# A change to a kernel

A Trainium2 kernel in raw Bass. Each change is traced through the code before it is run; then its result is given, and at the end why.

## The inputs

From the reference program:

~~~python
kernel_name = 'mk_lm_tower_d1_tok_ids1024_r4_413bc0'
~~~

The reference program's inputs, by name, type and shape:

~~~text
x: int32 [8, 512]
L0_tok_embed_table: float32 [500, 256]
L0_tok_conv_w: float32 [256, 1, 31]
L0_tok_conv_b: float32 [256]
L0_attn_w_qkv: float32 [256, 3072]
L0_attn_w_out: float32 [1024, 256]
L0_attn_b_out: float32 [256]
L0_ffn_router_w: float32 [8, 256]
L0_ffn_w1: float32 [256, 3072]
L0_ffn_w2: float32 [3072, 256]
~~~

## The kernel

This version passes the check below. Parts that the changes do not touch are left out, as marked.

~~~python
from contextlib import ExitStack
import concourse.bass as bass
from concourse import mybir
F32 = mybir.dt.float32
F32R = mybir.dt.float32r
BF16 = mybir.dt.bfloat16
I32 = mybir.dt.int32
U32 = mybir.dt.uint32
ALU = mybir.AluOpType
ACT = mybir.ActivationFunctionType
AX = mybir.AxisListType.X
P = 128
BATCHES, SEQ, DIM = 8, 512, 256
TOKENS = BATCHES * SEQ
# ... lines 15 to 18 left out
SCALE = DH ** -0.5
EPS = 1e-5
BLK = 32
CG = P // BLK
NBLK = SEQ // BLK
GROUPS = DIM // CG
SETS = GROUPS // 4
WIN = 2 * BLK
WPAD = 96
KC = DIM // P
TT = SEQ // P
PAIRS = INNER // P
COLS = P // TT
EXPERTS = 8
NARROW_W, MAXW = 256, 512
WIDTHS = [NARROW_W] * 4 + [MAXW] * 4
NARROW = sum(w == NARROW_W for w in WIDTHS)
WIDE = EXPERTS - NARROW
FC = MAXW // P
TOPK = 2
QROWS = TOKENS + P
FILLER_ROW = EXPERTS * QROWS
ROW = DIM + 2
# ... lines 42 to 47 stand in the diff
class Batch:
    def __init__(self, n, par, half):
        self.n, self.par, self.half = n, par, half
    def nth(self, per, k):
        return self.n * per + k
    def is_first(self, count):
        return isinstance(self.n, int) and self.n < count
# ... lines 55 to 60 stand in the diff
        self.upto = sbuf("upto", [P, EXPERTS, EXPERTS])
        self.end = sbuf("end", [P, EXPERTS])
        self.end_i = sbuf("end_i", [P, EXPERTS], I32)
        self.tile_no = sbuf("tile_no", [1, TABLE])
        self.expert_of = sbuf("expert_of", [1, TABLE], I32)
        self.row_of = sbuf("row_of", [1, TABLE], I32)
        self.apart = sbuf("apart", [1, TABLE], I32)
        self.consts, self.filler_ready, self.ends_ready, self.filled, self.chain, self.ready = (sem(n) for n in (
            "table_consts", "filler_ready", "ends_ready", "filled", "table_chain", "table_ready"))
def wait_apart(engine, sem, value, passed):
    engine.wait_ge(sem, value)
    engine.sem_inc(passed, 1)
def unless_none(fn):
    def part(b, *args):
        if b is not None:
            fn(b, *args)
    return part
def on_all(vector):
    return vector.partition_broadcast(P)
def tower(nc, x, embeddings, conv_w, conv_b, w_qkv, w_out, b_out, router_w, w1, w2, out):
    top = ExitStack()
    with top:
        bank = [top.enter_context(nc.psum_tensor(f"bank{i}", [P, 512], F32)) for i in range(8)]
        def sem(name):
            return top.enter_context(nc.semaphore(name))
        def sbuf(stack, name, shape, dt=F32):
# ... lines 87 to 93 stand in the diff
        store = sbuf(top, "store", [P, 3, TOTAL_W])
        table = Dispatch(lambda *args: sbuf(top, *args), sem)
        w1_first = sbuf(top, "w1_first", [P, 2, EXPERTS * MAXW], F32R)
        wqk_hi, wqk_lo = (w1_first[:, n].rearrange("p (k n) -> p k n", k=KC) for n in range(2))
        with ExitStack() as early:
            second_half = sbuf(early, "second_half", [P, 2 * EXPERTS * MAXW])[:]
        w1_second = sbuf(top, "w1_second", [P, 2, EXPERTS * MAXW], F32R)
        w1_parts = (w1_first, w1_second)
        w1_hi_ready, w1_lo_ready, w1_zero = (sem(n) for n in ("w1_hi_ready", "w1_lo_ready", "w1_zero"))
        h_stored = [sem(f"h_stored{n}") for n in range(3)]
        raw_in = [sem(f"raw_in{n}") for n in range(4)]
        with ExitStack() as attn_ctx:
            wv_t = sbuf(attn_ctx, "wv_t", [P, PAIRS, DIM])
            wo = sbuf(attn_ctx, "wo", [P, PAIRS, DIM])
            bo_all = sbuf(attn_ctx, "bo_all", [P, DIM])
            with ExitStack() as conv_ctx:
                convolve(nc, conv_ctx, sem, bank, ident, x, embeddings, conv_w, conv_b, w_qkv, w_out, b_out,
                         taps_d, h_d, store, h_stored, second_half, wqk_hi, wqk_lo, wv_t, wo, bo_all)
            with ExitStack() as ctx:
                attend(nc, ctx, sem, bank, ident, base, base0, router_w, w1, w2, h_d, store, h_stored, raw_in,
                       table, queue_d, out, second_half, wqk_hi, wqk_lo, wv_t, wo, bo_all,
                       w1_parts, w1_hi_ready, w1_lo_ready, w1_zero)
        with ExitStack() as ctx:
            experts(nc, ctx, sem, bank, ident, store, raw_in, table, queue_d, out, w1_parts, w1_lo_ready, w1_zero)
def convolve(nc, ctx, sem, bank, ident, x, embeddings, conv_w, conv_b, w_qkv, w_out, b_out,
             taps_d, h_d, store, h_stored, second_half, wqk_hi, wqk_lo, wv_t, wo, bo_all):
    def sbuf(name, shape, dt=F32):
        return ctx.enter_context(nc.sbuf_tensor(name, shape, dt))
    ids = sbuf("ids", [P, BLK], I32)
    rows = second_half.rearrange("p (i c) -> p i c", c=DIM)
# ... lines 124 to 135 left out
    ids_in, taps_in, bias_in, wqk_in, wv_in, wo_in = (sem(n) for n in (
        "ids_in", "taps_in", "bias_in", "wqk_in", "wv_in", "wo_in"))
    taps_out, windows_sp, windows_act, gathered = (sem(n) for n in (
        "taps_out", "windows_sp", "windows_act", "gathered"))
    padded_zero, padded_ready, ident_zero, ident_ready, masks_ready = (sem(n) for n in (
        "padded_zero", "padded_ready", "ident_zero", "ident_ready", "masks_ready"))
    rows_turned, turned_ready, banded_ready, conv_done, conv_added = (sem(n) for n in (
        "rows_turned", "turned_ready", "banded_ready", "conv_done", "conv_added"))
    wqk_hi_ready, wqk_lo_ready, wv_turned, wv_copied = (sem(n) for n in (
# ... lines 145 to 149 left out
    with nc.Block() as block:
        @block.sync
        def _(sp):
# ... lines 153 to 171 left out
        def _(pool):
            nc.gpsimd.memset(ident[:], 0.0).then_inc(ident_zero, 1)
            pool.wait_ge(ident_zero, 1)
            nc.gpsimd.affine_select(out=ident[:], in_=ident[:], compare_op=ALU.not_equal, fill=1.0, base=0,
                                    pattern=[[-1, P]], channel_multiplier=1).then_inc(ident_ready, 1)
            pool.wait_ge(ids_in, 16)
            for i in range(BLK):
                pool.indirect_dma_start(out=rows[:, i, :], out_offset=None, in_=embeddings,
                                        in_offset=bass.IndirectOffsetOnAxis(ap=ids[:, i:i + 1].bitcast(U32), axis=0)
# ... lines 181 to 186 left out
        def _(act):
# ... lines 188 to 208 left out
        def _(dve):
# ... lines 210 to 214 left out
            nc.vector.tensor_reduce(same_ch[:], ident[:].rearrange("p (i c) -> p c i", c=CG), AX, ALU.add
                                    ).then_inc(masks_ready, 1)
            nc.vector.tensor_reduce(tail_rows[:], ident[:, 0:CG * PAD], AX, ALU.add).then_inc(masks_ready, 1)
            nc.vector.tensor_reduce(head_rows[:], ident[:, CG * PAD:P], AX, ALU.add).then_inc(masks_ready, 1)
# ... lines 219 to 227 left out
            def add_bias(s):
# ... lines 229 to 233 left out
                bias = cb_all[:].rearrange("p (c g) -> p g c", c=CG)[:, 4 * s:4 * s + 4].unsqueeze(2
                    ).to_broadcast([P, 4, BLK, CG])
                nc.vector.tensor_tensor(dst, src, bias, ALU.add).then_inc(conv_added, 1)
# ... lines 237 to 247 left out
        def _(pe):
            def turn(s):
# ... lines 250 to 253 left out
                for g in range(4):
                    last = nc.tensor.transpose(bank[s % 4][:, P * g:P * g + P],
                                               rows.rearrange("p i (c g) -> p g (i c)", c=CG)[:, 4 * s + g],
# ... lines 257 to 280 left out
            turn(0)
            turn(1)
            for s in range(SETS):
                if s + 2 < SETS:
                    turn(s + 2)
# ... lines 286 to 293 left out
def store_h(sp, h_d, store, b):
    rows = store[b::BATCHES].rearrange("p a n -> p (a n)")[:, 0:BLK * DIM]
    return sp.dma_start(h_d.rearrange("(b s o) c -> s b (o c)", b=BATCHES, o=BLK)[:, b], rows)
# ... lines 297 to 309 left out
def attend(nc, ctx, sem, bank, ident, base, base0, router_w, w1, w2, h_d, store, h_stored, raw_in,
           table, queue_d, out, second_half, wqk_hi, wqk_lo, wv_t, wo, bo_all,
           w1_parts, w1_hi_ready, w1_lo_ready, w1_zero):
    def sbuf(name, shape, dt=F32):
        return ctx.enter_context(nc.sbuf_tensor(name, shape, dt))
# ... lines 315 to 343 left out
    row = sbuf("row", [P, TT, TOPK, ROW])
# ... lines 345 to 348 left out
    best_at = sbuf("best_at", [P, TT, 8], U32)
    best_atf = sbuf("best_atf", [P, TOPK, TT])
    top_sum = sbuf("top_sum", [P, TT])
    which = sbuf("which", [P, TOPK * TT, EXPERTS])
    counted = sbuf("counted", [P, TT * EXPERTS], BF16)
    place = sbuf("place", [P, TT, EXPERTS])
    placed = sbuf("placed", [P, TOPK * TT, EXPERTS])
    slotf = sbuf("slotf", [P, TOPK * TT])
    slot = sbuf("slot", [P, TOPK * TT], U32)
    before = sbuf("before", [P, P], BF16)
# ... lines 359 to 361 left out
    loaded = [sem(f"loaded{i}") for i in range(2)]
    stored = [sem(f"stored{i}") for i in range(2)]
    consts_pool, rw_in, rw_turned, rw_copied = (
        sem(n) for n in ("consts_pool", "rw_in", "rw_turned", "rw_copied"))
    ln_chain, stats_ready, var_ready, rstd_ready, xn_ready = (
        sem(n) for n in ("ln_chain", "stats_ready", "var_ready", "rstd_ready", "xn_ready"))
    res_ready, qk_psum, xt_hi_ready, xt_lo_ready, q_chain = (
        sem(n) for n in ("res_ready", "qk_psum", "xt_hi_ready", "xt_lo_ready", "q_chain"))
    q_shifted, q_exp_ready, q_inv_ready, q_ready, k_max_ready = (
        sem(n) for n in ("q_shifted", "q_exp_ready", "q_inv_ready", "q_ready", "k_max_ready"))
    k_exp_ready, k_psum, k_ready, tail_chain, tail_psum = (
        sem(n) for n in ("k_exp_ready", "k_psum", "k_ready", "tail_chain", "tail_psum"))
    ctx_ready, g_ready, m_hi_ready, m_lo_ready, res_added = (
        sem(n) for n in ("ctx_ready", "g_ready", "m_hi_ready", "m_lo_ready", "res_added"))
    stats2_ready, var2_ready, rstd2_ready, row_ready, x2t_ready = (
        sem(n) for n in ("stats2_ready", "var2_ready", "rstd2_ready", "row_ready", "x2t_ready"))
    prob_exp_ready, counted_ready, rank_psum, slots_ready, queued = (
        sem(n) for n in ("prob_exp_ready", "counted_ready", "rank_psum", "slots_ready", "queued"))
    route_chain, logits_psum, logits_ready, dve_passed, pool_passed = (
        sem(n) for n in ("route_chain", "logits_psum", "logits_ready", "dve_passed", "pool_passed"))
# ... lines 382 to 389 left out
    def steps(engine, step):
# ... lines 391 to 394 left out
        with engine.Fori(1, BATCHES // 2) as i:
# ... lines 396 to 400 left out
    with nc.Block() as block:
        @block.sync
        def _(sp):
            sp.dma_start(rw, router_w).then_inc(rw_in, 16)
            @unless_none
            def load(b):
                if not (b.is_first(2)):
                    sp.wait_ge(xn_ready, b.nth(1, -1))
                    sp.wait_ge(res_ready, b.nth(1, -1))
                if b.is_first(3):
                    sp.wait_ge(h_stored[b.n], 16 if b.n < 2 else 16 * (BATCHES - 2))
                first = b.n * SEQ if isinstance(b.n, int) else (b.n % BATCHES) * SEQ
                sp.dma_start(h_in[:, b.par], h_d[bass.ds(first, SEQ), :].rearrange("(t p) c -> p t c", p=P)
                             ).then_inc(loaded[b.par], 16)
                if b.is_first(2) and b.n == 1:
                    for later in range(2, BATCHES):
                        store_h(sp, h_d, store, later).then_inc(h_stored[2], 16)
                if b.is_first(3) and b.n == 2:
                    for n in range(3):
                        sp.dma_start(raw_place(store, n), raw_piece((w1, w2), n)).then_inc(raw_in[n], 16)
            @unless_none
            def store_h2(b):
                sp.wait_ge(res_added, b.nth(2, 2))
                sp.dma_start(out[bass.ds(b.n * SEQ, SEQ), :].rearrange("(t p) c -> p t c", p=P), res[:, b.par]
                             ).then_inc(stored[b.par], 16)
            def step(b, prev, nxt, old):
                load(nxt)
                store_h2(prev)
# ... lines 429 to 437 stand in the diff
                sp.dma_start(queue_d[bass.ds(at, P), :], table.filler[:]).then_inc(table.filled, 16)
            for s in stored:
                sp.wait_ge(s, 16 * BATCHES // 2)
        @block.gpsimd
        def _(pool):
            nc.gpsimd.memset(minus_half[:], -0.5).then_inc(consts_pool, 1)
            nc.gpsimd.memset(before[:], 1.0).then_inc(consts_pool, 1)
            nc.gpsimd.memset(every[:], 1.0).then_inc(consts_pool, 1)
            nc.gpsimd.memset(context[:], 0.0).then_inc(consts_pool, 1)
            nc.gpsimd.iota(expert_no[:, 0:WIDE], [[1, WIDE]], base=NARROW, channel_multiplier=0,
                           allow_small_or_imprecise_dtypes=True).then_inc(consts_pool, 1)
            nc.gpsimd.iota(expert_no[:, WIDE:], [[1, NARROW]], base=0, channel_multiplier=0,
                           allow_small_or_imprecise_dtypes=True).then_inc(consts_pool, 1)
            nc.gpsimd.iota(base0[:], [[QROWS, EXPERTS]], base=0, channel_multiplier=0,
                           allow_small_or_imprecise_dtypes=True).then_inc(consts_pool, 1)
            nc.gpsimd.iota(base[:], [[QROWS, EXPERTS]], base=0, channel_multiplier=0,
                           allow_small_or_imprecise_dtypes=True).then_inc(consts_pool, 1)
            nc.gpsimd.iota(token_no[:], [[P, TT]], base=0, channel_multiplier=1,
                           allow_small_or_imprecise_dtypes=True).then_inc(consts_pool, 1)
            nc.gpsimd.memset(table.filler[:], 0.0).then_inc(table.consts, 1)
            nc.gpsimd.memset(table.upto[:], 1.0).then_inc(table.consts, 1)
            nc.gpsimd.iota(table.tile_no[:], [[1, TABLE]], base=0, channel_multiplier=0,
                           allow_small_or_imprecise_dtypes=True).then_inc(table.consts, 1)
            pool.wait_ge(table.consts, 3)
            nc.gpsimd.affine_select(out=table.upto[:], in_=table.upto[:], compare_op=ALU.is_ge, fill=0.0, base=0,
# ... lines 463 to 468 stand in the diff
                                    pattern=[[1, P]], channel_multiplier=-1).then_inc(consts_pool, 1)
            @unless_none
            def residual(b):
                pool.wait_ge(loaded[b.par], (b.half + 1) * 16)
                if not (b.is_first(2)):
                    pool.wait_ge(stored[b.par], b.half * 16)
                    pool.wait_ge(row_ready, b.nth(1, -1))
                nc.gpsimd.tensor_tensor(res[:, b.par], h_in[:, b.par],
                                        bo_all[:].unsqueeze(1).to_broadcast([P, TT, DIM]), ALU.add
                                        ).then_inc(res_ready, 1)
            def root(b, mv, ve, r, ready, mid, done):
                wait_apart(pool, ready, b.nth(1, 1), pool_passed)
                nc.gpsimd.tensor_scalar(ve[:], mv[:, :, 1], EPS, None, ALU.add).then_inc(mid, 1)
                pool.wait_ge(mid, b.nth(1, 1))
                nc.gpsimd.tensor_tensor(r[:], ve[:], minus_half[:], ALU.pow).then_inc(done, 1)
            @unless_none
            def root1(b):
                root(b, mean_var, var_eps, rstd, stats_ready, var_ready, rstd_ready)
            @unless_none
            def root2(b):
                root(b, mean_var2, var_eps2, rstd2, stats2_ready, var2_ready, rstd2_ready)
            @unless_none
            def q_norm(b, u):
                pool.wait_ge(q_inv_ready, b.nth(Q_UNITS, u + 1))
                v = q[:, b.par, u // 2, 512 * (u % 2):512 * (u % 2) + 512].rearrange("p (h d) -> p h d", d=DH)
                nc.gpsimd.tensor_tensor(v, v, q_inv[:, b.par, u].unsqueeze(2).to_broadcast([P, 8, DH]), ALU.mult
                                        ).then_inc(q_ready, 1)
            @unless_none
            def enqueue(b):
                wait_apart(pool, slots_ready, b.nth(1, 1), pool_passed)
                for c in range(TOPK):
                    for t in range(TT):
                        pool.indirect_dma_start(
                            out=queue_d, in_=row[:, t, c, :], in_offset=None,
                            out_offset=bass.IndirectOffsetOnAxis(ap=slot[:, TT * c + t:TT * c + t + 1], axis=0)
# ... lines 504 to 513 left out
            def step(b, prev, nxt, old):
                enqueue(old)
                if b is None:
# ... lines 517 to 529 left out
            pool.wait_ge(queued, 16 * TOPK * TT * BATCHES)
        @block.scalar
        def _(act):
# ... lines 533 to 582 left out
            def step(b, prev, nxt, old):
# ... lines 584 to 595 left out
                if b is None:
# ... lines 597 to 623 left out
        def _(dve):
# ... lines 625 to 630 left out
            def link(ins, chain, b, per, n, apart=False):
                ins.then_inc(chain, 1)
                if apart:
# ... lines 634 to 637 left out
            def ln_stats(b):
# ... lines 639 to 641 left out
                link(last, ln_chain, b, LN_LINKS, 1, apart=True)
# ... lines 643 to 660 left out
            def q_shift(b, u):
# ... lines 662 to 666 left out
                nc.vector.tensor_tensor(v, src, q_max[:, u % 2].unsqueeze(2).to_broadcast([P, 8, DH]), ALU.subtract
                                        ).then_inc(q_shifted, 1)
            @unless_none
            def q_total(b, u):
                dve.wait_ge(q_exp_ready, b.nth(Q_UNITS, u + 1))
                v = q[:, b.par, u // 2, 512 * (u % 2):512 * (u % 2) + 512].rearrange("p (h d) -> p h d", d=DH)
                link(nc.vector.tensor_reduce(q_sum[:, u % 2], v, AX, ALU.add), q_chain, b, Q_LINKS,
# ... lines 674 to 683 left out
            def context_take(b, n):
# ... lines 685 to 688 left out
                for half in range(2):
                    r = slice(DH * half, DH * half + DH)
                    src = tail_bank(n)[r, 0:4 * DH].rearrange("p (a d) -> p a d", a=4)
                    last = nc.vector.tensor_tensor(context[r, 4 * n:4 * n + 4, r], src,
                                                   k_inv[r, 4 * n:4 * n + 4].unsqueeze(2).to_broadcast([DH, 4, DH]),
# ... lines 694 to 701 left out
            def add_attention(b):
                dve.wait_ge(res_ready, b.nth(1, 1))
                for n in range(2):
                    dve.wait_ge(tail_psum, b.nth(TAIL_USES, 8 + n))
                    r = res[:, b.par, 2 * n:2 * n + 2]
                    nc.vector.tensor_tensor(r, tail_bank(7 + n)[:].rearrange("p (t c) -> p t c", t=2), r, ALU.add
                                            ).then_inc(res_added, 1)
            @unless_none
            def ln2_stats(b):
# ... lines 711 to 713 left out
                link(last, tail_chain, b, TAIL_LINKS, 2, apart=True)
# ... lines 715 to 718 left out
            def ln2_apply(b):
                dve.wait_ge(rstd2_ready, b.nth(1, 1))
                if not (b.is_first(1)):
                    dve.wait_ge(queued, b.nth(16 * TOPK * TT, 0))
                for t in range(TT):
                    last = nc.vector.tensor_scalar(row[:, t, :, 0:DIM],
                                                   res[:, b.par, t].unsqueeze(1).to_broadcast([P, TOPK, DIM]),
# ... lines 726 to 728 left out
            def route_best(b):
                n = [0]
                def then(ins, apart=False):
                    n[0] += 1
                    link(ins, route_chain, b, ROUTE_LINKS, n[0], apart)
                dve.wait_ge(prob_exp_ready, b.nth(1, 1))
                then(nc.vector.tensor_scalar(prob[:], prob[:], 1.0, None, ALU.add))
                then(nc.vector.reciprocal(prob[:], prob[:]), apart=True)
                for t in range(TT):
                    last = nc.vector.max(best[:, t], prob[:, t])
                then(last, apart=True)
# ... lines 740 to 742 left out
                then(nc.vector.tensor_copy(best_atf[:], best_at[:, :, 0:TOPK].rearrange("p t c -> p c t")))
                full = [P, TOPK * TT, EXPERTS]
                then(nc.vector.tensor_tensor(
                    which[:], expert_no[:].unsqueeze(1).to_broadcast(full),
                    best_atf[:].rearrange("p c t -> p (c t)").unsqueeze(2).to_broadcast(full), ALU.is_equal))
                nc.vector.tensor_tensor(counted[:].rearrange("p (t e) -> p t e", t=TT), which[:, 0:TT],
                                        which[:, TT:2 * TT], ALU.add).then_inc(counted_ready, 1)
                assert n[0] == BEST_LINKS, n[0]
            @unless_none
            def route_slots(b):
                n = [BEST_LINKS]
                def then(ins, apart=False):
                    n[0] += 1
                    link(ins, route_chain, b, ROUTE_LINKS, n[0], apart)
                then(nc.vector.tensor_tensor(top_sum[:], best[:, :, 0], best[:, :, 1], ALU.add))
                then(nc.vector.tensor_scalar(top_sum[:], top_sum[:], 1e-20, None, ALU.add))
                then(nc.vector.reciprocal(top_sum[:], top_sum[:]))
                nc.vector.tensor_tensor(row[:, :, :, DIM], best[:, :, 0:TOPK],
                                        top_sum[:].unsqueeze(2).to_broadcast([P, TT, TOPK]), ALU.mult)
                then(nc.vector.tensor_copy(row[:].bitcast(I32)[:, :, :, DIM + 1],
                                           token_no[:].unsqueeze(2).to_broadcast([P, TT, TOPK])))
                then(nc.vector.tensor_scalar(token_no[:], token_no[:], float(SEQ), None, ALU.add))
                dve.wait_ge(rank_psum, b.nth(1, 1))
                rank = tail_bank(11)[:, P:P + (TT + 1) * EXPERTS].rearrange("p (t e) -> p t e", e=EXPERTS)
                then(nc.vector.tensor_tensor(place[:], rank[:, 0:TT], base[:].unsqueeze(1).to_broadcast(
                    [P, TT, EXPERTS]), ALU.add))
                then(nc.vector.tensor_tensor(base[:], rank[:, TT], base[:], ALU.add))
                for c in range(TOPK):
# ... lines 771 to 773 left out
                then(nc.vector.tensor_reduce(slotf[:], placed[:], AX, ALU.add))
# ... lines 775 to 777 left out
            def w1_low(last, kk):
                dve.wait_ge(w1_hi_ready, kk + 1)
                hi, lo = (piece(store, kk, w1_parts[kk][:, part]) for part in range(2))
                for (src, high), (_, dst) in zip(hi, lo):
                    done = nc.vector.tensor_tensor(dst, src, high.bitcast(F32), ALU.subtract)
                done.then_inc(w1_lo_ready, 1)
            def step(b, prev, nxt, old):
# ... lines 785 to 793 left out
                if b is None:
# ... lines 795 to 810 left out
                add_attention(prev)
                ln2_stats(prev)
                k_max(b, 2)
                k_max(b, 3)
                ln2_apply(prev)
                if b is None:
                    w1_low(prev, 1)
                k_max(b, 4)
                k_max(b, 5)
                ln_apply(nxt)
                k_max(b, 6)
                k_max(b, 7)
                xt_low(nxt, 0)
                xt_low(nxt, 1)
            steps(dve, step)
            n = [0]
            def chained(ins):
                n[0] += 1
                ins.then_inc(table.chain, 1)
                dve.wait_ge(table.chain, n[0])
            space, at = x2_t[:].rearrange("p k n -> p (k n)"), [0]
            def taken(rows, n):
                at[0] += n
# ... lines 834 to 840 stand in the diff
            chained(nc.vector.tensor_copy(table.count_i[:], table.count[:]))
            nc.vector.tensor_scalar(table.count_i[:], table.count_i[:], 7, None, ALU.logical_shift_right
                                    ).then_inc(table.ends_ready, 1)
            dve.wait_ge(table.ends_ready, 1)
            chained(nc.vector.tensor_copy(table.tiles[:], table.count_i[:]))
            dve.wait_ge(table.consts, 4)
            chained(nc.vector.tensor_tensor(upto_tiles, table.upto[:], table.tiles[:].unsqueeze(1).to_broadcast(
                [P, EXPERTS, EXPERTS]), ALU.mult))
            chained(nc.vector.tensor_reduce(table.end[:], upto_tiles, AX, ALU.add))
            full = [1, TABLE, EXPERTS]
            chained(nc.vector.tensor_tensor(passed, table.end[0:1].unsqueeze(1).to_broadcast(full),
                                         table.tile_no[:].unsqueeze(2).to_broadcast(full), ALU.is_le))
            chained(nc.vector.tensor_reduce(expert_f, passed, AX, ALU.add))
            chained(nc.vector.tensor_tensor(passed, passed, table.tiles[0:1].unsqueeze(1).to_broadcast(full),
                                            ALU.mult))
            chained(nc.vector.tensor_reduce(start_f, passed, AX, ALU.add))
            chained(nc.vector.tensor_tensor(start_f, table.tile_no[:], start_f, ALU.subtract))
# ... lines 858 to 868 stand in the diff
        @block.tensor
        def _(pe):
            pe.wait_ge(rw_in, 16)
            for kk in range(KC):
                last = nc.tensor.transpose(bank[0][:, EXPERTS * kk:EXPERTS * kk + EXPERTS], rw[:, P * kk:P * kk + P],
                                           ident[0:EXPERTS, 0:EXPERTS])
            last.then_inc(rw_turned, 1)
            pe.wait_ge(rw_copied, 2)
            pe.wait_ge(consts_pool, 10)
            def first(b):
                return b.is_first(1)
            def qk_free(b, use):
                prev = use - 3
                if prev < 0:
                    if first(b):
                        return
                    pe.wait_ge(k_exp_ready, b.nth(PAIRS, prev + 1))
                elif prev < 2:
                    pe.wait_ge(xt_lo_ready, b.nth(KC, prev + 1))
                elif prev < 2 + Q_UNITS:
                    pe.wait_ge(q_shifted, b.nth(Q_UNITS, prev - 1))
                else:
                    pe.wait_ge(k_exp_ready, b.nth(PAIRS, prev - 9))
# ... lines 892 to 1009 left out
            def ranks(b):
                pe.wait_ge(counted_ready, b.nth(1, 1))
                for t in range(TT + 1):
                    o = tail_bank(11)[:, P + EXPERTS * t:P + EXPERTS * t + EXPERTS]
                    terms = [(every, s) for s in range(t)] + [(before, t)] * (t < TT)
# ... lines 1015 to 1045 left out
                k_unit(b, 5)
                k_turn(b, 3)
                x2_turn(prev)
                k_unit(b, 6)
                k_turn(b, 4)
                k_unit(b, 7)
                xt(nxt, 0)
                xt(nxt, 1)
                k_turn(b, 5)
                router(prev)
                k_turn(b, 6)
                k_turn(b, 7)
            steps(pe, step)
def experts(nc, ctx, sem, bank, ident, store, raw_in, table, queue_d, out, w1_parts, w1_lo_ready, w1_zero):
    def sbuf(name, shape, dt=F32):
        return ctx.enter_context(nc.sbuf_tensor(name, shape, dt))
    w2_hi = sbuf("w2_hi", [P, EXPERTS * FC, DIM], F32R)
    w2_lo = sbuf("w2_lo", [P, EXPERTS * FC, DIM], F32R)
    rows = sbuf("queue_rows", [P, SLOTS, ROW])
    x_hi = sbuf("x_hi", [P, 2, DIM], F32R)
    x_lo = sbuf("x_lo", [P, 2, DIM], F32R)
    relu = sbuf("relu", [P, 2, MAXW])
    act_w = sbuf("act_w", [P, 2, MAXW])
# ... lines 1069 to 1081 stand in the diff
    def need(engine, s, value):
        if not isinstance(value, int) or value > 0:
            engine.wait_ge(s, value)
    def all_turns(engine, step):
        def of_turn(turn):
            first = engine.value_load(table.expert_of[0:1, bass.ds(turn * SLOTS, 1)], min_val=0,
                                      max_val=EXPERTS - 1)
            with engine.If(first < WIDE):
                for u in range(SLOTS):
                    step(turn, u, MAXW)
            with engine.Else():
                for u in range(SLOTS):
                    step(turn, u, NARROW_W)
        of_turn(0)
        with engine.Fori(1, TILES // SLOTS) as i:
            of_turn(i)
    with nc.Block() as block:
# ... lines 1099 to 1117 stand in the diff
                nc.gpsimd.memset(a[:, :, NARROW_W:MAXW], 0.0).then_inc(halves_zero, 1)
# ... lines 1119 to 1147 stand in the diff
        def _(act):
            def w2_high(n):
                act.wait_ge(raw_in[n], 16)
                for src, dst in piece(store, n, w2_hi):
                    last = nc.scalar.activation(dst, src, ACT.Copy)
                last.then_inc(w2_hi_ready, 1)
            def x_high(j, u):
                need(act, x_turned, j + 1)
                need(act, up_done, j - 1)
                nc.scalar.activation(x_hi[:, u % 2], bank[u % 2][:, 0:DIM], ACT.Copy).then_inc(x_hi_ready, 1)
            def take_relu(j, u, width):
                need(act, up_done, j + 1)
                need(act, act_ready, j - 1)
                nc.scalar.activation(relu[:, u % 2, 0:width], bank[2 + u % 2][:, 0:width], ACT.Relu
                                     ).then_inc(relu_ready, 1)
            def act_high(j, u, width):
                need(act, act_turned, j + 1)
                need(act, down_done, j - 1)
                nc.scalar.activation(a_hi[:, u % 2, 0:width], bank[4 + u % 2][:, 0:width], ACT.Copy
                                     ).then_inc(a_hi_ready, 1)
            def take_y(turn, u):
                need(act, down_done, turn * SLOTS + u + 1)
                need(act, added[u % RING], adds_before(turn, u) * 16)
                nc.scalar.activation(y[:, u % RING], bank[6 + u % 2][:, 0:DIM], ACT.Copy).then_inc(y_ready, 1)
            def step(turn, u, width):
                j = turn * SLOTS + u
                take_relu(j, u, width)
                x_high(j + AHEAD, u)
                if not isinstance(j, int) or j >= 1:
                    act_high(j - 1, u + 1, width)
                if not isinstance(j, int) or j >= 2:
                    take_y(turn, u - 2)
            w2_high(2)
            x_high(0, 0)
            x_high(1, 1)
            w2_high(3)
            act.wait_ge(table.ready, 1)
            all_turns(act, step)
            act_high(TILES - 1, 1, MAXW)
            take_y(TILES // SLOTS - 1, SLOTS - 2)
            take_y(TILES // SLOTS - 1, SLOTS - 1)
        @block.vector
        def _(dve):
            def w2_low(n):
                dve.wait_ge(w2_hi_ready, n - 1)
                for (src, hi), (_, dst) in zip(piece(store, n, w2_hi), piece(store, n, w2_lo)):
                    last = nc.vector.tensor_tensor(dst, src, hi.bitcast(F32), ALU.subtract)
                last.then_inc(w2_lo_ready, 1)
            def x_low(j, u):
# ... lines 1197 to 1202 stand in the diff
                nc.vector.scalar_tensor_tensor(out=act_w[:, u % 2, 0:width], in0=relu[:, u % 2, 0:width],
                                               scalar=rows[:, u, DIM:DIM + 1], in1=relu[:, u % 2, 0:width],
                                               op0=ALU.mult, op1=ALU.mult).then_inc(act_ready, 1)
            def act_low(j, u, width):
                need(dve, a_hi_ready, j + 1)
                nc.vector.tensor_tensor(a_lo[:, u % 2, 0:width], bank[4 + u % 2][:, 0:width],
                                        a_hi[:, u % 2, 0:width].bitcast(F32), ALU.subtract).then_inc(a_lo_ready, 1)
# ... lines 1210 to 1215 stand in the diff
            w2_low(2)
            x_low(0, 0)
            x_low(1, 1)
            w2_low(3)
            dve.wait_ge(table.ready, 1)
            all_turns(dve, step)
            act_low(TILES - 1, 1, MAXW)
        @block.tensor
        def _(pe):
            def x_turn(j, u, slot, turn):
                need(pe, rows_in[slot], (turn + 1) * 16)
                need(pe, x_lo_ready, j - 1)
                for k in range(KC):
                    last = nc.tensor.transpose(bank[u % 2][:, P * k:P * k + P], rows[:, slot, P * k:P * k + P],
                                               ident[:])
                last.then_inc(x_turned, 1)
            def split_product(o, pairs, parts):
                n = 0
                for lh, ll, rh, rl in pairs:
                    for a, c in ((lh, rh), (lh, rl), (ll, rh)):
                        n += 1
                        last = nc.tensor.matmul(o, a, c, start=(n == 1), stop=(n == parts))
                return last
            def up(j, u, e, width):
                need(pe, x_lo_ready, j + 1)
                need(pe, act_ready, j - 1)
                w = bass.ds(e * MAXW, width)
# ... lines 1243 to 1246 left out
            def act_turn(j, u, width):
                need(pe, act_ready, j + 1)
                need(pe, a_lo_ready, j - 1)
# ... lines 1250 to 1252 left out
                last.then_inc(act_turned, 1)
            def down(j, u, e, width):
                chunks = width // P
                need(pe, a_lo_ready, j + 1)
                need(pe, y_ready, j - 1)
                hi, lo = (w[:].rearrange("p c n -> p (c n)") for w in (w2_hi, w2_lo))
                at = [bass.ds(e * (FC * DIM) + f * DIM, DIM) for f in range(chunks)]
                split_product(bank[6 + u % 2][:, 0:DIM], [
                    (a_hi[:, u % 2, P * f:P * f + P], a_lo[:, u % 2, P * f:P * f + P], hi[:, at[f]], lo[:, at[f]])
                    for f in range(chunks)], 3 * chunks).then_inc(down_done, 1)
            def load_expert(j):
                return pe.value_load(table.expert_of[0:1, bass.ds(j, 1)], min_val=0, max_val=EXPERTS - 1)
            def step(turn, u, width):
                j = turn * SLOTS + u
# ... lines 1267 to 1269 left out
                if u + 1 < SLOTS:
                    e[u + 1] = load_expert(j + 1)
                x_turn(j + AHEAD, u, (u + AHEAD) % SLOTS, turn + (u + AHEAD) // SLOTS)
                if not isinstance(j, int) or j >= 1:
                    act_turn(j - 1, u + 1, width)
                if isinstance(j, int) and j == 2:
                    pe.wait_ge(w2_lo_ready, 2)
                    pe.wait_ge(pads_zero, 2)
                if not isinstance(j, int) or j >= 2:
# ... lines 1279 to 1282 left out
            pe.wait_ge(table.ready, 1)
            pe.wait_ge(w1_lo_ready, KC)
            pe.wait_ge(w1_zero, 2 * KC)
            pe.wait_ge(halves_zero, 3)
            all_turns(pe, step)
            act_turn(TILES - 1, 1, MAXW)
            for u in range(2):
                down(TILES - 2 + u, u, load_expert(TILES - 2 + u), MAXW)
_INS = ['x', 'L0_tok_embed_table', 'L0_tok_conv_w', 'L0_tok_conv_b', 'L0_attn_w_qkv', 'L0_attn_w_out',
        'L0_attn_b_out', 'L0_ffn_router_w', 'L0_ffn_w1', 'L0_ffn_w2']
def kernel(**inputs):
# ... lines 1294 to 1298 left out
    for name in _INS:
        a = np.ascontiguousarray(inputs[name])
        if name == "x":
            a = np.concatenate([a[:, SEQ - PAD:], a[:, :SEQ - PAD]], axis=1)
            a = np.ascontiguousarray(a.reshape(BATCHES, NBLK, BLK).transpose(1, 0, 2).reshape(P, BLK))
        arrays[f"in_{name}"] = a
        args.append(nc.dram_tensor(f"in_{name}", a.shape, mybir.dt.from_np(a.dtype), kind="ExternalInput").ap())
    out = nc.dram_tensor("out", (TOKENS + P, DIM), F32, kind="ExternalOutput").ap()
    tower(nc, *args, out)
    r = run_bass_kernel_spmd(nc, [arrays], core_ids=[0])
    return r.results[0]["out"][:TOKENS].reshape(BATCHES, SEQ, DIM)
~~~

## The check

Each version is built for the chip and then run in the instruction-level simulator with its race detector on. The run must end, and the outputs must be finite and agree with the reference within bounds. A version can fail by a data race, a semaphore race, a deadlock, NaN or inf, wrong values, a read of memory that it has not written, or a refusal by the build. The simulator fills memory that was never written with NaN and refuses most reads of bytes that still belong to an earlier tile. The race detector takes semaphore waits and drains, with what follows from them, as order. Queue order serves between TensorE's matmuls and transposes, except in the row-tile case below; on another engine it does not order a compute instruction's write after an earlier compute instruction's read, whatever the distance. It also counts as data races, when nothing orders them, two engines on one PSUM bank and 32-partition quadrant, reads included; two matmuls from different row tiles of one tiling mode into one bank and quadrant; and two Pool instructions in which different Q7 cores both read or both write the same 16 partitions, the cores being counted from each operand's start partition. A wait on an engine's compute instruction covers its earlier compute instructions. Most reads of SBUF or PSUM bytes last written under another tensor's name are refused, padding included.

## Change 1, to the kernel above

~~~diff
--- before.py
+++ after.py
@@ -42,6 +42,7 @@
 TILES = 72
 AHEAD = 2
 TABLE = TILES + AHEAD
+FILLERS = TABLE - TOKENS * TOPK // P
 SLOTS = 8
 RING = 4
 TOTAL_W = sum(WIDTHS)
@@ -55,6 +56,7 @@
 class Dispatch:
     def __init__(self, sbuf, sem):
         self.filler = sbuf("filler", [P, ROW])
+        self.filler_at = sbuf("filler_at", [P, FILLERS, 2], I32)
         self.count = sbuf("count", [P, EXPERTS])
         self.count_i = sbuf("count_i", [P, EXPERTS], I32)
         self.tiles = sbuf("tiles", [P, EXPERTS])
@@ -87,7 +89,7 @@
             return stack.enter_context(nc.sbuf_tensor(name, shape, dt))
         taps_d = nc.dram_tensor("taps_d", [DIM, WPAD], F32).ap()
         h_d = nc.dram_tensor("h_d", [TOKENS, DIM], F32).ap()
-        queue_d = nc.dram_tensor("queue_d", [FILLER_ROW + P, ROW], F32).ap()
+        queue_d = nc.dram_tensor("queue_d", [FILLER_ROW + FILLERS * P, ROW], F32).ap()
         ident = sbuf(top, "ident", [P, P])
         base = sbuf(top, "base", [P, EXPERTS])
         base0 = sbuf(top, "base0", [P, EXPERTS])
@@ -429,9 +431,13 @@
             steps(sp, step)
             sp.wait_ge(w1_lo_ready, 1)
             sp.dma_start(raw_place(store, 3), raw_piece((w1, w2), 3)).then_inc(raw_in[3], 16)
-            sp.wait_ge(table.filler_ready, 1)
+            sp.wait_ge(table.filler_ready, 3)
             sp.dma_start(out[TOKENS:TOKENS + P, :], table.filler[:, 0:DIM]).then_inc(table.filled, 16)
-            sp.dma_start(queue_d[FILLER_ROW:FILLER_ROW + P, :], table.filler[:]).then_inc(table.filled, 16)
+            sp.dma_start(queue_d[FILLER_ROW:, :].rearrange("(k p) n -> p k n", p=P),
+                         table.filler[:].unsqueeze(1).to_broadcast([P, FILLERS, ROW])).then_inc(table.filled, 16)
+            sp.wait_ge(table.filled, 32)
+            sp.dma_start(queue_d[FILLER_ROW:, :].bitcast(I32).rearrange("(k p) n -> p k n", p=P)[:, :, DIM:],
+                         table.filler_at[:]).then_inc(table.filled, 16)
             sp.wait_ge(table.ends_ready, 1)
             for e in range(EXPERTS):
                 at = sp.value_load(table.end_i[0:1, e:e + 1], min_val=0, max_val=FILLER_ROW)
@@ -463,6 +469,9 @@
                                     pattern=[[1, EXPERTS], [-1, EXPERTS]], channel_multiplier=0
                                     ).then_inc(table.consts, 1)
             nc.gpsimd.iota(table.filler[:].bitcast(I32)[:, DIM + 1:ROW], [[1, 1]], base=TOKENS, channel_multiplier=1
+                           ).then_inc(table.filler_ready, 1)
+            nc.gpsimd.memset(table.filler_at[:, :, 0], 0).then_inc(table.filler_ready, 1)
+            nc.gpsimd.iota(table.filler_at[:, :, 1], [[P, FILLERS]], base=0, channel_multiplier=1
                            ).then_inc(table.filler_ready, 1)
             pool.wait_ge(consts_pool, 9)
             nc.gpsimd.affine_select(out=before[:], in_=before[:], compare_op=ALU.is_gt, fill=0.0, base=0,
@@ -834,7 +843,7 @@
                 return space[0:rows, at[0] - n:at[0]]
             passed = taken(1, TABLE * EXPERTS).rearrange("p (t e) -> p t e", e=EXPERTS)
             upto_tiles = taken(P, EXPERTS * EXPERTS).rearrange("p (t e) -> p t e", e=EXPERTS)
-            expert_f, start_f, differs, no_rows = (taken(1, TABLE) for _ in range(4))
+            expert_f, start_f, differs = (taken(1, TABLE) for _ in range(3))
             chained(nc.vector.tensor_copy(table.end_i[:], base[:]))
             chained(nc.vector.tensor_tensor(table.count[:], base[:], base0[:], ALU.subtract))
             chained(nc.vector.tensor_scalar(table.count[:], table.count[:], float(P - 1), None, ALU.add))
@@ -858,11 +867,9 @@
             chained(nc.vector.tensor_scalar(start_f, start_f, float(P), None, ALU.mult))
             chained(nc.vector.scalar_tensor_tensor(out=start_f, in0=expert_f, scalar=float(QROWS), in1=start_f,
                                                 op0=ALU.mult, op1=ALU.add))
-            chained(nc.vector.tensor_scalar(table.row_of[:], start_f, float(FILLER_ROW), None, ALU.min))
-            chained(nc.vector.tensor_scalar(no_rows, expert_f, float(EXPERTS), None, ALU.is_ge))
-            chained(nc.vector.tensor_copy(differs, no_rows))
+            chained(nc.vector.tensor_copy(table.row_of[:], start_f))
+            chained(nc.vector.memset(differs[:, 0:1], 0.0))
             chained(nc.vector.tensor_tensor(differs[:, 1:], expert_f[:, 1:], expert_f[:, 0:TABLE - 1], ALU.not_equal))
-            chained(nc.vector.tensor_tensor(differs, differs, no_rows, ALU.max))
             chained(nc.vector.tensor_scalar(table.apart[:], differs, 16.0, None, ALU.mult))
             nc.vector.tensor_scalar(table.expert_of[:], expert_f, float(EXPERTS - 1), None, ALU.min
                                     ).then_inc(table.ready, 1)
@@ -1069,13 +1076,14 @@
     a_hi = sbuf("a_hi", [P, 2, MAXW], F32R)
     a_lo = sbuf("a_lo", [P, 2, MAXW], F32R)
     y = sbuf("y", [P, RING, DIM])
+    token_at = sbuf("token_at", [P, SLOTS], U32)
     rows_in = [sem(f"rows_in{i}") for i in range(SLOTS)]
     pads_zero = sem("pads_zero")
     w2_hi_ready, w2_lo_ready, x_turned, x_hi_ready, x_lo_ready, up_done, relu_ready, act_ready = (sem(n) for n in (
         "w2_hi_ready", "w2_lo_ready", "x_turned", "x_hi_ready", "x_lo_ready", "up_done", "relu_ready", "act_ready"))
-    act_turned, a_hi_ready, a_lo_ready, down_done, y_ready, pool_passed3 = (sem(n) for n in (
-        "act_turned", "a_hi_ready", "a_lo_ready", "down_done", "y_ready", "pool_passed3"))
-    halves_zero = sem("halves_zero")
+    act_turned, a_hi_ready, a_lo_ready, down_done, y_ready, may_add = (sem(n) for n in (
+        "act_turned", "a_hi_ready", "a_lo_ready", "down_done", "y_ready", "may_add"))
+    halves_zero, row_used, sp_passed = (sem(n) for n in ("halves_zero", "row_used", "sp_passed"))
     added = [sem(f"added{i}") for i in range(RING)]
     def adds_before(turn, u):
         return turn * (SLOTS // RING) + u // RING
@@ -1099,19 +1107,28 @@
         @block.sync
         def _(sp):
             sp.wait_ge(table.ready, 1)
-            sp.wait_ge(table.filled, 16 * (EXPERTS + 2))
-            def load(j, u, turn):
-                at = sp.value_load(table.row_of[0:1, bass.ds(j, 1)], min_val=0, max_val=FILLER_ROW)
-                if turn is not None:
-                    sp.wait_ge(added[u % RING], (adds_before(turn, u) + 1) * 16)
-                sp.dma_start(rows[:, u], queue_d[bass.ds(at, P), :]).then_inc(rows_in[u], 16)
+            sp.wait_ge(table.filled, 16 * (EXPERTS + 3))
+            def load(j):
+                at = sp.value_load(table.row_of[0:1, j:j + 1], min_val=0, max_val=FILLER_ROW + (FILLERS - 1) * P)
+                if j >= SLOTS:
+                    sp.wait_ge(row_used, j - SLOTS + 1)
+                sp.dma_start(rows[:, j % SLOTS], queue_d[bass.ds(at, P), :]).then_inc(rows_in[j % SLOTS], 16)
+            def allow(j):
+                sp.wait_ge(y_ready, j + 1)
+                if j >= RING:
+                    differs16 = sp.value_load(table.apart[0:1, j:j + 1], min_val=0, max_val=16)
+                for before in range(max(0, j - RING + 1), j):
+                    if before < RING:
+                        sp.wait_ge(added[before % RING], 16)
+                    else:
+                        wait_apart(sp, added[before % RING], differs16 + 16 * (before // RING), sp_passed)
+                sp.sem_inc(may_add, 1)
             for j in range(SLOTS):
-                load(j, j, None)
-            with sp.Fori(1, TILES // SLOTS) as i:
-                for u in range(SLOTS):
-                    load(i * SLOTS + u, u, i - 1)
-            for u in range(AHEAD):
-                load(TILES + u, u, TILES // SLOTS - 1)
+                load(j)
+            for j in range(TILES):
+                if j + SLOTS < TILES + AHEAD:
+                    load(j + SLOTS)
+                allow(j)
         @block.gpsimd
         def _(pool):
             for a in (act_w[:], a_hi[:].bitcast(F32), a_lo[:].bitcast(F32)):
@@ -1119,29 +1136,13 @@
             for w in (w2_hi, w2_lo):
                 pad = w[:].bitcast(F32)[:, WIDE * FC:].rearrange("p (e c) n -> p e (c n)", c=FC)
                 nc.gpsimd.memset(pad[:, :, 2 * DIM:], 0.0).then_inc(pads_zero, 1)
-            def add(turn, u):
-                j = turn * SLOTS + u
-                wait_apart(pool, y_ready, j + 1, pool_passed3)
-                if not isinstance(j, int) or j >= RING:
-                    differs16 = pool.value_load(table.apart[0:1, bass.ds(j, 1)], min_val=0, max_val=16)
-                for back in range(1, RING):
-                    if isinstance(j, int) and j < back:
-                        continue
-                    if isinstance(j, int) and j - back < RING:
-                        wait_apart(pool, added[(u - back) % RING], 16, pool_passed3)
-                    else:
-                        wait_apart(pool, added[(u - back) % RING], adds_before(turn, u - back) * 16 + differs16,
-                                   pool_passed3)
+            pool.wait_ge(table.ready, 1)
+            for j in range(TILES):
+                pool.wait_ge(may_add, j + 1)
                 pool.indirect_dma_start(
-                    out=out, in_=y[:, u % RING, :], in_offset=None, compute_op=ALU.add,
-                    out_offset=bass.IndirectOffsetOnAxis(ap=rows[:, u, DIM + 1:ROW].bitcast(U32), axis=0)
-                ).then_inc(added[u % RING], 16)
-            pool.wait_ge(table.ready, 1)
-            for j in range(SLOTS):
-                add(0, j)
-            with pool.Fori(1, TILES // SLOTS) as i:
-                for u in range(SLOTS):
-                    add(i, u)
+                    out=out, in_=y[:, j % RING, :], in_offset=None, compute_op=ALU.add,
+                    out_offset=bass.IndirectOffsetOnAxis(ap=token_at[:, j % SLOTS:j % SLOTS + 1], axis=0)
+                ).then_inc(added[j % RING], 16)
             for s in added:
                 pool.wait_ge(s, 16 * TILES // RING)
         @block.scalar
@@ -1197,6 +1198,11 @@
                 need(dve, x_hi_ready, j + 1)
                 nc.vector.tensor_tensor(x_lo[:, u % 2], bank[u % 2][:, 0:DIM], x_hi[:, u % 2].bitcast(F32),
                                         ALU.subtract).then_inc(x_lo_ready, 1)
+            def take_token(turn, u):
+                if not isinstance(turn, int):
+                    dve.wait_ge(added[u % RING], adds_before(turn - 1, u + RING) * 16)
+                nc.vector.tensor_copy(token_at[:, u:u + 1], rows[:, u, DIM + 1:ROW].bitcast(U32)
+                                      ).then_inc(row_used, 1)
             def square(j, u, width):
                 need(dve, relu_ready, j + 1)
                 need(dve, act_turned, j - 1)
@@ -1210,6 +1216,7 @@
             def step(turn, u, width):
                 j = turn * SLOTS + u
                 square(j, u, width)
+                take_token(turn, u)
                 x_low(j + AHEAD, u)
                 if not isinstance(j, int) or j >= 1:
                     act_low(j - 1, u + 1, width)
~~~

### Trace

1. The hunks in order.
   - Constants: `FILLERS = 74 - 4096*2//128 = 10`.
   - `Dispatch`: new `filler_at` [P, 10, 2] I32, 80 bytes per partition.
   - `queue_d` grows to 33792 + 1280 rows.
   - SP in `attend`: wait on `filler_ready` 3, broadcast store, wait on `filled` 32, store of `filler_at`.
   - Pool: a memset and an iota into `filler_at`.
   - DVE table: `no_rows` goes, `row_of` loses its minimum, `differs[:, 0:1]` is memset.
   - `experts`: new `token_at` [P, 8] U32; semaphores `may_add`, `row_used`, `sp_passed`; `pool_passed3` goes.
   - SP there: unrolled `load`/`allow`.
   - Pool there: unrolled adds waiting on `may_add`, indices from `token_at`.
   - DVE there: `take_token` between `square` and `x_low`.

2. Does `row_of` stay inside `queue_d`? The number of real tiles T is at least 8192/128 = 64. Past T, `expert_f` is 8 and the start is T, so the row is 33792 + 128*(j - T). At j = 73 and T = 64 it is 34944, which equals `FILLER_ROW + (FILLERS - 1) * P`. The load then ends at row 35072, the new size. T is at most 71 (the sum of eight ceilings of a total of 64 exact tiles), so filler indices run 0 to 9. These values are exact in fp32, and `tensor_copy` to I32 keeps them.

3. Are the filler rows complete before use? `filler_ready` is incremented by three Pool instructions: the iota into `filler`, the memset of column 0, the iota of column 1. The value 3 requires all of them. The two writes to `filler_at` touch different words, and both start at partition 0, so each core stays on its own partitions. The iota gives 128*k + p, that is tokens 0 to 1279; the gate word is 0.

4. Are the DMAs legal and ordered? The broadcast repeats a source in a middle dimension with partitions in dim 0; the Trainium skill's DMA page says that a source may repeat while a destination may not, and here each destination row is named once. The second store overwrites columns 256 and 257 of the same rows. `sp.wait_ge(table.filled, 32)` needs the full 16 of both earlier DMAs, so it cannot be met by a mixture. The runs are 8 bytes, 80 per engine, far from the descriptor limit. The eight expert fills end no later than (e+1)*4224, below 33792 at e = 7, so they do not meet the filler rows. The total is 3 + 8 DMAs, matching `16 * (EXPERTS + 3)`.

5. `differs`: its place in the space from `taken` follows `expert_f` and `start_f`, as before; only `no_rows` at the end is gone. The memset covers element 0, the comparison elements 1 to 73, each chained. Every byte is written before `table.apart` reads it.

6. Filler adds now touch real tokens. Can two adds of one row overlap? At the first filler tile, `expert_f` goes from 7 (or lower) to 8, so `differs16` is 16. For j = 64, SP waits on added[1] >= 16 + 240 (before = 61, 61//4 = 15), and likewise for 62 and 63: tiles 61 to 63 have landed. Tile 60 landed earlier, since `take_y` for tile 64 waited on its ring slot. Later filler tiles have differs 0, but SP reaches their `allow` after those waits, and filler tiles hold disjoint tokens. Their rows and gates are zero, so y is zero. Padding rows at TOKENS + p occur once per expert and are separated by the expert change.

7. `allow` by hand. j = 0: no earlier add. j = 3: waits 16 on added[0..2]. j = 5: 16 on added[2] and added[3], then differs16 + 16 on added[0]. With differs 0 that needs tile 0 only; with differs 16 it needs tile 4. j = 71: before 68, 69, 70 have quotient 17, so 272 or 288. The final 16*18 = 288 is consistent. Two adds on one `added` semaphore are never in flight together, because the next y in that slot waits for the former add; so no partial counts mix.

8. What orders Pool's DMA j after ACT's y and DVE's `token_at`? SP waits `y_ready` j + 1 before `sem_inc(may_add, 1)`, and Pool waits `may_add` j + 1. The y needs `down`, which needs `a_lo_ready` j + 1 from `act_low(j)`, issued on DVE after `take_token(j)`. A wait on that covers the earlier copy. For j up to 65, `load(j + 8)` also waits `row_used` j + 1 directly.

9. Is `token_at[u]` overwritten while an add still reads it? In turn t the wait is `adds_before(t - 1, u + 4) * 16` = (2(t-1) + 1 + u//4)*16. Tile j - 8 has ring ordinal 2(t-1) + u//4, so its completion gives exactly that count. For t = 1, u = 0 it is 16, tile 0; for t = 8, u = 7 it is 16*16, tile 63, whose ordinal is 15. Turn 0 has no earlier reader.

10. Is a `rows` slot reloaded too early? Readers of tile j - 8 are `x_turn` on PE, `square` on DVE and `take_token`. `load(j)` waits `row_used` j - 7, which covers `take_token(j - 8)` and the earlier `square`; that `square` waited on relu, hence on `up`, `x_low` and the transposes. The indirect DMA no longer reads `rows`. `take_token` itself reads a row that PE's `rows_in` wait has already proved landed, through the same chain. The token number stays below 2^24, so the DVE copy is exact.

11. Is there a cycle? SP at iteration j waits `take_token(j)` (for the load) and then y of j. `take_token(j)` needs add j - 8 and `square(j)`. PE step j needs rows of j + 2, loaded at SP iteration j - 6, whose predecessor `allow(j - 7)` needs y of j - 7, made in step j - 5. `take_y(j - 2)` in step j needs add j - 6, allowed at SP iteration j - 6, which needs only `take_token(j - 6)`. All arrows point backwards. At the end, loads stop at tile 73 (j = 65, `row_used` 66) and `allow` runs to 71; DVE increments 72 times. No cycle.

12. Build matters. `token_at` adds 32 bytes and `filler_at` 80; the attention total cannot be formed because lines are left out. The net is two more semaphores. SP now performs 74 + 68 `value_load`s without a loop; the Trainium skill does not say how many live registers a sequencer has, though each value is dead after its own load or `allow`. The operands are plain: I32 memset and iota in SBUF, and DVE U32 copies on [P, 1].

13. Weighing: no fault follows from the printed lines. The riskiest new access is the rewriting of `token_at` under an outstanding indirect add, closed by `dve.wait_ge(added[u % RING], adds_before(turn - 1, u + RING) * 16)`. The filler adds onto real tokens are closed by the expert change in `differs`. The remaining doubt is build resources on SP. A pass is forecast.

Verdict before the run: it passes the check (chance of passing: 80 in 100).

### Result

The version passed the check.

## Why change 1 passed

A near version failed with a data race:

~~~text
RaceCondition: Single-core race (core 0)
READ(out) without proper synchronization with prior op WRITE(out) that updates added1 to 288, but this READ only waited on added1 >= 272. Both are SDMA packets (numbered per (queue, engine) ring, over the whole run, in the order their producers registered them): prior is packet #165 on SWDGE queue 0 (qPoolDynamic) engine 0; current is packet #166 on SWDGE queue 0 (qPoolDynamic) engine 0: same ring (engine 0), but no packet from #165 up to (not including) #166 carries DMB, and a bit on the later packet itself orders nothing before it. Remedy: DMB on the earlier packet (or one between them) if t [cut]
[cut]
~~~

From that version to this one (the hunks that bear on the fault; 2 others are left out):

~~~diff
--- before.py
+++ after.py
@@ -43,4 +43,5 @@
 AHEAD = 2
 TABLE = TILES + AHEAD
+FILLERS = TABLE - TOKENS * TOPK // P
 SLOTS = 8
 RING = 4
@@ -56,4 +57,5 @@
     def __init__(self, sbuf, sem):
         self.filler = sbuf("filler", [P, ROW])
+        self.filler_at = sbuf("filler_at", [P, FILLERS, 2], I32)
         self.count = sbuf("count", [P, EXPERTS])
         self.count_i = sbuf("count_i", [P, EXPERTS], I32)
@@ -88,5 +90,5 @@
         taps_d = nc.dram_tensor("taps_d", [DIM, WPAD], F32).ap()
         h_d = nc.dram_tensor("h_d", [TOKENS, DIM], F32).ap()
-        queue_d = nc.dram_tensor("queue_d", [FILLER_ROW + P, ROW], F32).ap()
+        queue_d = nc.dram_tensor("queue_d", [FILLER_ROW + FILLERS * P, ROW], F32).ap()
         ident = sbuf(top, "ident", [P, P])
         base = sbuf(top, "base", [P, EXPERTS])
@@ -430,7 +432,11 @@
             sp.wait_ge(w1_lo_ready, 1)
             sp.dma_start(raw_place(store, 3), raw_piece((w1, w2), 3)).then_inc(raw_in[3], 16)
-            sp.wait_ge(table.filler_ready, 1)
+            sp.wait_ge(table.filler_ready, 3)
             sp.dma_start(out[TOKENS:TOKENS + P, :], table.filler[:, 0:DIM]).then_inc(table.filled, 16)
-            sp.dma_start(queue_d[FILLER_ROW:FILLER_ROW + P, :], table.filler[:]).then_inc(table.filled, 16)
+            sp.dma_start(queue_d[FILLER_ROW:, :].rearrange("(k p) n -> p k n", p=P),
+                         table.filler[:].unsqueeze(1).to_broadcast([P, FILLERS, ROW])).then_inc(table.filled, 16)
+            sp.wait_ge(table.filled, 32)
+            sp.dma_start(queue_d[FILLER_ROW:, :].bitcast(I32).rearrange("(k p) n -> p k n", p=P)[:, :, DIM:],
+                         table.filler_at[:]).then_inc(table.filled, 16)
             sp.wait_ge(table.ends_ready, 1)
             for e in range(EXPERTS):
@@ -464,4 +470,7 @@
                                     ).then_inc(table.consts, 1)
             nc.gpsimd.iota(table.filler[:].bitcast(I32)[:, DIM + 1:ROW], [[1, 1]], base=TOKENS, channel_multiplier=1
+                           ).then_inc(table.filler_ready, 1)
+            nc.gpsimd.memset(table.filler_at[:, :, 0], 0).then_inc(table.filler_ready, 1)
+            nc.gpsimd.iota(table.filler_at[:, :, 1], [[P, FILLERS]], base=0, channel_multiplier=1
                            ).then_inc(table.filler_ready, 1)
             pool.wait_ge(consts_pool, 9)
@@ -859,5 +868,5 @@
             chained(nc.vector.scalar_tensor_tensor(out=start_f, in0=expert_f, scalar=float(QROWS), in1=start_f,
                                                 op0=ALU.mult, op1=ALU.add))
-            chained(nc.vector.tensor_scalar(table.row_of[:], start_f, float(FILLER_ROW), None, ALU.min))
+            chained(nc.vector.tensor_copy(table.row_of[:], start_f))
             chained(nc.vector.memset(differs[:, 0:1], 0.0))
             chained(nc.vector.tensor_tensor(differs[:, 1:], expert_f[:, 1:], expert_f[:, 0:TABLE - 1], ALU.not_equal))
@@ -1099,7 +1108,7 @@
         def _(sp):
             sp.wait_ge(table.ready, 1)
-            sp.wait_ge(table.filled, 16 * (EXPERTS + 2))
+            sp.wait_ge(table.filled, 16 * (EXPERTS + 3))
             def load(j):
-                at = sp.value_load(table.row_of[0:1, j:j + 1], min_val=0, max_val=FILLER_ROW)
+                at = sp.value_load(table.row_of[0:1, j:j + 1], min_val=0, max_val=FILLER_ROW + (FILLERS - 1) * P)
                 if j >= SLOTS:
                     sp.wait_ge(row_used, j - SLOTS + 1)
~~~

The change drops `no_rows`, so two neighbouring filler tiles now get `differs` 0 and their accumulates into `out` may be in flight together. That is sound only if filler tiles name different rows.

In the near version `table.row_of` was clamped with `float(FILLER_ROW)`, so every filler tile read the same block, whose tokens are TOKENS + p. Its message fits this. `added1` reaching 288 is the eighteenth add on that ring slot, tile 69. The accumulate that waited only for 272 is likely tile 70, since `16 * (before // RING)` with quotient 17 and `differs16` 0 gives 272.

Here `tensor_copy(table.row_of[:], start_f)` sends each filler tile to its own 128 rows, and the store of `table.filler_at` puts tokens 128k + p there, with k up to 9. The rows are disjoint, so no order between fillers is needed. Against real tiles, the step of `expert_f` to 8 makes `differs16` 16 at the first filler.

The rule: an accumulating DMA must wait for an earlier DMA that writes the same bytes. It stands on the Trainium skill's DMA page, and the message shows that sharing a ring does not replace the wait. The separate `token_at` hazard is closed by the wait on `added` in `take_token`.

On a chip. No chip run of this version is shown, and a pass in the simulator leaves that open.

The trace in hindsight. The forecast was right. Step 6 decided it: the first filler waits for the real tiles, and later fillers "hold disjoint tokens".

Step 4 is false in "below 33792 at e = 7": the bound (7 + 1)*4224 equals 33792. It is an exclusive end, so no filler row is met.

Step 11 is false in "which needs only `take_token(j-6)`": `allow` also executes `sp.wait_ge(y_ready, j + 1)` and waits on up to three earlier adds. Those all belong to tile j - 6 or earlier, so no cycle follows.

The pass settles, for the build and the simulator, step 12's open doubts about SP's unrolled `value_load`s and about the attention space.

To carry over. When a change removes the waits between accumulating DMAs, check that every pair then left unordered names different destination rows, filler and padding tiles included. Where the kind of tile changes, check that the wait for all earlier adds remains.
